# A change to a kernel

A Trainium2 kernel in raw Bass. Each change is traced through the code before it is run; then its result is given, and at the end why.

## The inputs

The reference program's inputs, by name, type and shape:

~~~text
L0_attn_x: float32 [16, 512, 256]
L0_attn_ln0_w: float32 [256]
L0_attn_ln0_b: float32 [256]
L0_attn_ln1_w: float32 [4, 256]
L0_attn_ln1_b: float32 [4, 256]
L0_attn_ln2_w: float32 [4, 256]
L0_attn_ln2_b: float32 [4, 256]
L0_attn_time_decay: float32 [4, 256]
L0_attn_time_first: float32 [4, 256]
L0_attn_tmk: float32 [4, 256]
L0_attn_tmv: float32 [4, 256]
L0_attn_tmr: float32 [4, 256]
L0_attn_Wk: float32 [4, 256, 256]
L0_attn_Wv: float32 [4, 256, 256]
L0_attn_Wr: float32 [4, 256, 256]
L0_attn_Wo: float32 [4, 256, 256]
L0_attn_cmk: float32 [4, 256]
L0_attn_cmr: float32 [4, 256]
L0_attn_Wck: float32 [4, 1024, 256]
L0_attn_Wcv: float32 [4, 256, 1024]
L0_attn_Wcr: float32 [4, 256, 256]
L0_ffn_Wc: float32 [256, 32, 4]
L0_ffn_bc: float32 [32, 4]
L0_ffn_W1: float32 [32, 4, 256, 32]
L0_ffn_b1: float32 [32, 4, 32]
L0_ffn_W2: float32 [32, 4, 256, 32]
L0_ffn_b2: float32 [32, 4, 256]
~~~

## The kernel

This version passes the check below. Lines that stand in the diff are not repeated here, as marked.

~~~python
import concourse.bass as bass
from concourse import mybir
from contextlib import ExitStack
F32 = mybir.dt.float32
ALU = mybir.AluOpType
ACT = mybir.ActivationFunctionType
AX = mybir.AxisListType
P = 128
SEQS, T, C, F = 16, 512, 256, 1024
LAYERS = 4
CB, FB, TT = C // P, F // P, T // P
STEPS = LAYERS * SEQS
EPS = 1e-5
NEG = -1e38
(LN1W, LN1B, LN2W, LN2B, DECAY, FIRST, TMK, TMV, TMR, CMK, CMR) = range(11)
NPAR = 11
G = 32
E_, S_, EF = 32, 4, 32
ES = E_ * S_
CH = 2
CHUNKS = SEQS // CH
CTT = CH * TT
NG = CH * T // G
def rwkv_moe(nc, x_in, ln0, par_in, kvr_in, wo_in, wck_in, wcr_in, wcv_in, ident_in,
             wc_in, bctie_in, w1_in, b1_in, w2_in, b2_in, out):
    outer = ExitStack()
    with outer:
        x = outer.enter_context(nc.sbuf_tensor("x", [P, SEQS, TT, C], F32))
        ident = outer.enter_context(nc.sbuf_tensor("ident", [P, P], F32))
        eps_pow = outer.enter_context(nc.sbuf_tensor("eps_pow", [P, CTT], F32))
# ... lines 31 to 36 stand in the diff
def first_norms(nc, x, ident, eps_pow, x_in, ln0, ident_in):
    ctx = ExitStack()
    with ctx:
        def sb(name, shape):
            return ctx.enter_context(nc.sbuf_tensor(name, shape, F32))
        def sem(name):
            return ctx.enter_context(nc.semaphore(name))
        ln0_sb = sb("ln0_sb", [P, 2, C])
        spare = sb("spare0", [P, 1])
        st = sb("st", [P, TT, 6])
        mv = sb("mv", [P, TT, 2])
        ve = sb("ve", [P, TT])
        rstd = sb("rstd", [P, TT])
        x_loaded = [sem("x_even_loaded"), sem("x_odd_loaded")]
        const_loaded, const_set = sem("const_loaded"), sem("const_set")
        stats_done, aggr_done, var_done, rstd_done, norm_done = (
            sem("stats_done"), sem("aggr_done"), sem("var_done"), sem("rstd_done"), sem("norm_done"))
        scaled = sem("scaled")
        block = ctx.enter_context(nc.Block())
        @block.sync
        def _(sp):
            sp.dma_start(ln0_sb[:], ln0.unsqueeze(0).to_broadcast([P, 2, C])).then_inc(const_loaded, 16)
            sp.dma_start(ident[:], ident_in).then_inc(const_loaded, 16)
            def load(s, odd):
                sp.dma_start(x[:, bass.ds(s, 1), :, :].rearrange("p s t c -> p (s t) c"),
                             x_in[bass.ds(s, 1)].rearrange("s (t p) c -> p (s t) c", p=P)).then_inc(x_loaded[odd], 16)
            load(0, 0)
            load(1, 1)
            with sp.Fori(1, SEQS // 2) as pair:
                for odd in range(2):
                    s = 2 * pair
                    sp.wait_ge(stats_done, 2 * (s + odd) - 3)
                    load(s + odd, odd)
            sp.wait_ge(const_loaded, 32)
        @block.gpsimd
        def _(pool):
            pool.memset(eps_pow[:], -0.5).then_inc(const_set, 1)
            pool.wait_ge(const_set, 1)
            with pool.Fori(0, 2 * SEQS) as n:
                pool.wait_ge(var_done, n + 1)
                pool.tensor_tensor(rstd[:], ve[:], eps_pow[:, 0:TT], ALU.pow).then_inc(rstd_done, 1)
        @block.vector
        def _(dve):
            dve.wait_ge(const_loaded, 32)
            with dve.Fori(0, SEQS // 2) as pair:
                for odd in range(2):
                    s = 2 * pair + odd
                    xs = x[:, bass.ds(s, 1), :, :].rearrange("p s t c -> p (s t) c")
                    held(dve, spare[:], x_loaded[odd], 16 * pair + 16)
                    for r in range(2):
                        if r:
                            held(dve, spare[:], norm_done, 2 * s + 1)
                        for t in range(TT):
                            last = dve.bn_stats(st[:, t, :], xs[:, t, :])
                        last.then_inc(stats_done, 1)
                        held(dve, spare[:], stats_done, 2 * s + r + 1)
                        for t in range(TT):
                            last = dve.bn_aggr(mv[:, t, :], st[:, t, :])
                        last.then_inc(aggr_done, 1)
                        dve.wait_ge(aggr_done, 2 * s + r + 1)
                        dve.tensor_scalar(ve[:], mv[:, :, 1], EPS, None, ALU.add).then_inc(var_done, 1)
                        dve.wait_ge(rstd_done, 2 * s + r + 1)
                        for t in range(TT):
                            last = dve.tensor_scalar(xs[:, t, :], xs[:, t, :], mv[:, t, 0:1], rstd[:, t:t + 1],
                                                     ALU.subtract, ALU.mult)
                        last.then_inc(norm_done, 1)
                    dve.wait_ge(norm_done, 2 * s + 2)
                    dve.tensor_tensor(xs, xs, ln0_sb[:, 0:1, :].to_broadcast([P, TT, C]), ALU.mult).then_inc(scaled, 1)
                    dve.wait_ge(scaled, s + 1)
                    dve.tensor_tensor(xs, xs, ln0_sb[:, 1:2, :].to_broadcast([P, TT, C]), ALU.add)
def layers(nc, x, ident, eps_pow, par_in, kvr_in, wo_in, wck_in, wcr_in, wcv_in):
    ctx = ExitStack()
    with ctx:
        def sb(name, shape):
            return ctx.enter_context(nc.sbuf_tensor(name, shape, F32))
        def sem(name):
            return ctx.enter_context(nc.semaphore(name))
        U = [P, CB, T]
        spare = sb("spare1", [P, 1])
        par = sb("par", [P, NPAR, LAYERS, CB])
        kvr_w = sb("kvr_w", [P, 3, CB, C])
        wo_w = sb("wo_w", [P, CB, C])
        wck_w = sb("wck_w", [P, CB, F])
        wcr_w = sb("wcr_w", [P, CB, C])
        wcv_w = sb("wcv_w", [P, FB, C])
        st = [sb(f"st{a}", [P, TT, 6]) for a in range(2)]
        mv = [sb(f"mv{a}", [P, TT, 2]) for a in range(2)]
        ve = [sb(f"ve{a}", [P, TT]) for a in range(2)]
        rstd = [sb(f"rstd{a}", [P, TT]) for a in range(2)]
        xd = [sb(f"xd{a}", U) for a in range(2)]
        h = [sb(f"h{a}", [P, CB, T + 1]) for a in range(2)]
        xk, xv, xr = sb("xk", U), sb("xv", U), sb("xr", U)
        xk2, xr2 = sb("xk2", U), sb("xr2", U)
        kf = sb("kf", [P, FB, T])
        th2 = sb("th2", [P, TT * C])
        k_sb, v_sb, th = sb("k_sb", U), sb("v_sb", U), sb("th", U)
        pp = sb("pp", [P, CB, T + 1])
        aa = sb("aa", [P, CB, T + 1])
        bb = sb("bb", [P, CB, T + 1])
        e1b, e2b = sb("e1b", U), sb("e2b", U)
        nd = sb("nd", U)
        e12 = sb("e12", [P, 2, CB, T])
        m1, rw = sb("m1", U), sb("rw", U)
        pairs = [ctx.enter_context(nc.psum_tensor(f"pair{a}", [P, 2, 512], F32)) for a in range(4)]
        par_loaded, par_exp, par_ready = sem("par_loaded"), sem("par_exp"), sem("par_ready")
        edges = sem("edges")
        kvr_loaded, wo_loaded, ck_loaded, cv_loaded = sem("kvr_loaded"), sem("wo_loaded"), sem("ck_loaded"), sem("cv_loaded")
        stats = [sem("stats1"), sem("stats2")]
        aggr = [sem("aggr1"), sem("aggr2")]
        var = [sem("var1"), sem("var2")]
        rs = [sem("rstd1_ready"), sem("rstd2_ready")]
        xn = [sem("xn1"), sem("xn2")]
        tr = [sem("tr1"), sem("tr2")]
        hs = [sem("h1_ready"), sem("h2_ready")]
        ds_ = [sem("d1_ready"), sem("d2_ready")]
        mixed1, mixed2 = sem("mixed1"), sem("mixed2")
        k_done, v_done, r_done = sem("k_done"), sem("v_done"), sem("r_done")
        k_copied, v_copied, th_ready = sem("k_copied"), sem("v_copied"), sem("th_ready")
        pp_ready, e1_arg, e2_arg = sem("pp_ready"), sem("e1_arg"), sem("e2_arg")
        nd_ready, e12_arg, e12_ready = sem("nd_ready"), sem("e12_arg"), sem("e12_ready")
        e1b_ready, e2b_ready, ev_ready = sem("e1b_ready"), sem("e2b_ready"), sem("ev_ready")
        states = sem("states")
        m1_ready, m2_ready, m3_ready = sem("m1_ready"), sem("m2_ready"), sem("m3_ready")
        num_ready, den_ready, ln_ready, rden_ready = sem("num_ready"), sem("den_ready"), sem("ln_ready"), sem("rden_ready")
        gated, rw_ready = sem("gated"), sem("rw_ready")
        wo_done, x_mid = sem("wo_done"), sem("x_mid")
        cr_done, th2_ready = sem("cr_done"), sem("th2_ready")
        ck_done, relu_done, kf_ready = sem("ck_done"), sem("relu_done"), sem("kf_ready")
        cv_done, gated2, x_done = sem("cv_done"), sem("gated2"), sem("x_done")
# ... lines 166 to 172 stand in the diff
        def seq(n):
            return x[:, bass.ds(n % SEQS, 1), :, :].rearrange("p s t c -> p (s t) c")
        def col(which, n, cb):
            return par[:, which, bass.ds(n // SEQS, 1), cb]
# ... lines 177 to 194 stand in the diff
                for j, m in enumerate(blocks):
                    for cb in range(CB):
                        last = pe.matmul(pair[:, j, :], w[:, cb, m * P:(m + 1) * P], inp[:, cb, :],
                                         start=cb == 0, stop=cb == CB - 1)
                last.then_inc(done, 1)
            def token_major(pair, inp, w, nb, done):
                for t in range(TT):
                    for b in range(nb):
                        last = pe.matmul(pair[:, t // 2, (t % 2) * C:(t % 2 + 1) * C], inp[:, b, t * P:(t + 1) * P],
# ... lines 204 to 210 stand in the diff
                        last = pe.transpose(pair[:, cb, t * P:(t + 1) * P], xt[:, t, cb * P:(cb + 1) * P], ident[:])
                last.then_inc(tr[a], 1)
# ... lines 213 to 354 stand in the diff
                    power(0, i + 1)
                    diff(0, i + 1)
            power(0, 0)
            diff(0, 0)
            pipeline(pool, step)
        @block.vector
        def _(dve):
            def norm_stats(a, n):
                xs = seq(n)
                for t in range(TT):
                    last = dve.bn_stats(st[a][:, t, :], xs[:, t, :])
                last.then_inc(stats[a], 1)
                held(dve, spare[:], stats[a], n + 1)
# ... lines 368 to 379 stand in the diff
                last.then_inc(xn[a], 1)
            def mix(dst, a, which, n, ready):
                for cb in range(CB):
                    last = dve.scalar_tensor_tensor(dst[:, cb, :], xd[a][:, cb, :], col(which, n, cb), h[a][:, cb, 0:T],
# ... lines 384 to 392 stand in the diff
            def step(i, now, prev, nxt):
# ... lines 394 to 406 stand in the diff
                    last.then_inc(pp_ready, 1)
# ... lines 408 to 483 stand in the diff
            mix1(0, False)
            pipeline(dve, step)
def experts(nc, x, ident, eps_pow, x_in, wc_in, bctie_in, w1_in, b1_in, w2_in, b2_in, out):
    ctx = ExitStack()
    with ctx:
        def sb(name, shape):
            return ctx.enter_context(nc.sbuf_tensor(name, shape, F32))
        def sem(name):
            return ctx.enter_context(nc.semaphore(name))
        spare = sb("spare2", [P, 1])
        wc = sb("wc", [P, CB, ES])
        bct = sb("bct", [P, 1 + T])
        w1 = sb("w1", [P, CB, ES, EF])
        w2 = sb("w2", [P, E_, C])
        b1 = sb("b1", [P, E_])
        b2 = sb("b2", [P, C])
        st, mv = sb("st_e", [P, CTT, 6]), sb("mv_e", [P, CTT, 2])
        ve, rstd = sb("ve_e", [P, CTT]), sb("rstd_e", [P, CTT])
        xo = sb("xo", [P, CTT, C])
        xnT = sb("xnT", [P, CB, T])
        lg = sb("lg", [P, CH, T])
        gmax = sb("gmax", [P, CH, T // G])
        pT = sb("pT", [P, 2, ES])
        big = sb("big", [P, CB * ES * NG])
        perm_x = big[:].rearrange("p (cb es n) -> p cb es n", cb=CB, es=ES)
        res_t = big[:].rearrange("p (n cb es) -> p n cb es", cb=CB, es=ES)
        inner = sb("inner", [P, E_, NG])
        res = sb("res", [P, 2, C])
        ps_lg = ctx.enter_context(nc.psum_tensor("ps_lg", [P, 2, 512], F32))
        ps_a = ctx.enter_context(nc.psum_tensor("ps_a", [P, 4, 512], F32))
        ps_o = ctx.enter_context(nc.psum_tensor("ps_o", [P, 2, 512], F32))
        loaded, xo_loaded, x1_done = sem("loaded"), sem("xo_loaded"), sem("x1_done")
        stats, aggr, var, rs, xn = sem("stats_e"), sem("aggr_e"), sem("var_e"), sem("rs_e"), sem("xn_e")
        trd, xT, lgd, lgs, gm, perm = sem("trd"), sem("xT"), sem("lgd"), sem("lgs"), sem("gm"), sem("perm")
        pTd, pTc, gat, gatc = sem("pTd"), sem("pTc"), sem("gat"), sem("gatc")
        w1d, b1d, inn = sem("w1d"), sem("b1d"), sem("inn")
        w2d, resT, rtd, rc, od, fin, stored = (sem("w2d"), sem("resT"), sem("rtd"), sem("rc"), sem("od"), sem("fin"),
                                               sem("stored"))
        block = ctx.enter_context(nc.Block())
        def rows(c):
            return x[:, bass.ds(c * CH, CH), :, :].rearrange("p s t c -> p (s t) c")
        W1G = 16
        W2E = 512 // (CB * NG)
        @block.sync
# ... lines 528 to 573 stand in the diff
                            es = (q * W1G + e) * S_ + s
                            for cb in range(CB):
                                last = pe.matmul(ps_a[EF * s:EF * s + EF, q, e * NG:(e + 1) * NG], w1[:, cb, es, :],
                                                 perm_x[:, cb, es, :], start=cb == 0, stop=cb == CB - 1,
                                                 tile_position=(0, EF * s))
                    last.then_inc(w1d, 1)
# ... lines 580 to 587 stand in the diff
                                last = pe.matmul(ps_a[:, s, (j * CB + cb) * NG:(j * CB + cb + 1) * NG],
                                                 w2[EF * s:EF * s + EF, q * W2E + j, cb * P:(cb + 1) * P],
                                                 inner[EF * s:EF * s + EF, q * W2E + j, :], start=True, stop=True,
                                                 tile_position=(EF * s, 0))
# ... lines 592 to 633 stand in the diff
                    last = dve.bn_stats(st[:, t, :], xs[:, t, :])
                last.then_inc(stats, 1)
                held(dve, spare[:], stats, c + 1)
# ... lines 637 to 678 stand in the diff
                            ps_a[:, s, :].rearrange("p (e cb n) -> p e cb n", e=W2E, cb=CB))
# ... lines 680 to 692 stand in the diff
    from concourse.bass_utils import run_bass_kernel_spmd
    a = {n: np.asarray(v) for n, v in inputs.items()}
    f = np.float32
    def cols(v):
        return v.reshape(LAYERS, CB, P).transpose(2, 0, 1)
    def rows(v, nb):
        l, o, i = v.shape
        return v.transpose(0, 2, 1).reshape(l, nb, P, o).transpose(0, 2, 1, 3).reshape(l, P, nb * o)
    L0 = {n[8:]: v for n, v in a.items() if n.startswith("L0_attn_")}
    names = ["ln1_w", "ln1_b", "ln2_w", "ln2_b", "time_decay", "time_first", "tmk", "tmv", "tmr", "cmk", "cmr"]
    arrays = {
        "x_in": L0["x"],
        "ln0": np.stack([L0["ln0_w"], L0["ln0_b"]]),
        "par_in": np.stack([cols(L0[n]) for n in names], axis=1),
        "kvr_in": np.concatenate([rows(L0[n], CB) for n in ("Wk", "Wv", "Wr")], axis=2),
        "wo_in": rows(L0["Wo"], CB),
        "wck_in": rows(L0["Wck"], CB),
        "wcr_in": rows(L0["Wcr"], CB),
        "wcv_in": rows(L0["Wcv"], FB),
        "ident_in": np.eye(P, dtype=f),
        "wc_in": a["L0_ffn_Wc"].reshape(CB, P, ES).transpose(1, 0, 2),
        "bctie_in": np.concatenate([a["L0_ffn_bc"].reshape(ES, 1),
                                    np.broadcast_to(np.tile(np.linspace(0.0, 1e-6, G, dtype=f), T // G), (ES, T))], axis=1),
        "w1_in": a["L0_ffn_W1"].reshape(ES, CB, P, EF).transpose(2, 1, 0, 3),
        "b1_in": a["L0_ffn_b1"].transpose(1, 2, 0).reshape(S_ * EF, E_),
        "w2_in": a["L0_ffn_W2"].transpose(1, 3, 0, 2).reshape(S_ * EF, E_, C),
        "b2_in": a["L0_ffn_b2"].reshape(ES, C),
    }
    nc = bacc.Bacc("TRN2", target_bir_lowering=False, num_devices=1)
    args = {}
    for n, v in arrays.items():
        arrays[n] = v = np.ascontiguousarray(v)
        args[n] = nc.dram_tensor(n, v.shape, mybir.dt.from_np(v.dtype), kind="ExternalInput").ap()
    args["out"] = nc.dram_tensor("out", (SEQS, T, C), F32, kind="ExternalOutput").ap()
    rwkv_moe(nc, **args)
    r = run_bass_kernel_spmd(nc, [arrays], core_ids=[0])
    return r.results[0]["out"]
~~~

## The check

Each version is built for the chip and then run in the instruction-level simulator with its race detector on. The run must end, and the outputs must be finite and agree with the reference within bounds. A version can fail by a data race, a semaphore race, a deadlock, NaN or inf, wrong values, a read of memory that it has not written, or a refusal by the build. The simulator fills memory that was never written with NaN and refuses most reads of bytes that still belong to an earlier tile. The race detector takes semaphore waits and drains, with what follows from them, as order. Queue order serves between TensorE's matmuls and transposes, except in the row-tile case below; on another engine it does not order a compute instruction's write after an earlier compute instruction's read, whatever the distance. It also counts as data races, when nothing orders them, two engines on one PSUM bank and 32-partition quadrant, reads included; two matmuls from different row tiles of one tiling mode into one bank and quadrant; and two Pool instructions in which different Q7 cores both read or both write the same 16 partitions, the cores being counted from each operand's start partition. A wait on an engine's compute instruction covers its earlier compute instructions. Most reads of SBUF or PSUM bytes last written under another tensor's name are refused, padding included.

## Change 1, to the kernel above

~~~diff
--- before.py
+++ after.py
@@ -31,6 +31,9 @@
         first_norms(nc, x, ident, eps_pow, x_in, ln0, ident_in)
         layers(nc, x, ident, eps_pow, par_in, kvr_in, wo_in, wck_in, wcr_in, wcv_in)
         experts(nc, x, ident, eps_pow, x_in, wc_in, bctie_in, w1_in, b1_in, w2_in, b2_in, out)
+def need(engine, sem, count):
+    if not isinstance(count, int) or count > 0:
+        engine.wait_ge(sem, count)
 def held(dve, spare, sem, count):
     dve.wait_ge(sem, count)
     dve.memset(spare, 0.0)
@@ -166,7 +169,8 @@
         block = ctx.enter_context(nc.Block())
         def pipeline(engine, step):
             step(0, True, False, True)
-            with engine.Fori(1, STEPS - 1) as i:
+            step(1, True, True, True)
+            with engine.Fori(2, STEPS - 1) as i:
                 step(i, True, True, True)
             step(STEPS - 1, True, True, False)
             step(STEPS, False, True, False)
@@ -177,18 +181,21 @@
         @block.sync
         def _(sp):
             sp.dma_start(par[:], par_in).then_inc(par_loaded, 16)
-            with sp.Fori(0, LAYERS) as l:
+            def load(l):
                 def layer(t):
                     return t[bass.ds(l, 1)].rearrange("l p n -> (l p) n")
-                sp.wait_ge(r_done, SEQS * l)
+                need(sp, r_done, SEQS * l)
                 sp.dma_start(kvr_w[:].rearrange("p a b c -> p (a b c)"), layer(kvr_in)).then_inc(kvr_loaded, 16)
-                sp.wait_ge(wo_done, SEQS * l)
+                need(sp, wo_done, SEQS * l)
                 sp.dma_start(wo_w[:].rearrange("p b c -> p (b c)"), layer(wo_in)).then_inc(wo_loaded, 16)
-                sp.wait_ge(ck_done, 4 * SEQS * l)
+                need(sp, ck_done, 4 * SEQS * l)
                 sp.dma_start(wcr_w[:].rearrange("p b c -> p (b c)"), layer(wcr_in)).then_inc(ck_loaded, 16)
                 sp.dma_start(wck_w[:].rearrange("p b c -> p (b c)"), layer(wck_in)).then_inc(ck_loaded, 16)
-                sp.wait_ge(cv_done, SEQS * l)
+                need(sp, cv_done, SEQS * l)
                 sp.dma_start(wcv_w[:].rearrange("p b c -> p (b c)"), layer(wcv_in)).then_inc(cv_loaded, 16)
+            load(0)
+            with sp.Fori(1, LAYERS) as l:
+                load(l)
         @block.tensor
         def _(pe):
             def channel_major(pair, w, inp, blocks, done):
@@ -204,7 +211,7 @@
                                          w[:, b, :], start=b == 0, stop=b == nb - 1)
                 last.then_inc(done, 1)
             def transposes(pair, a, n):
-                pe.wait_ge(xn[a], n + 1)
+                need(pe, xn[a], n + 1)
                 xt = xd[a][:].rearrange("p a b -> p (a b)").rearrange("p (t c) -> p t c", t=TT)
                 for cb in range(CB):
                     for t in range(TT):
@@ -213,142 +220,142 @@
             def step(i, now, prev, nxt):
                 m = i - 1
                 if now:
-                    pe.wait_ge(kvr_loaded, 16 * (i // SEQS) + 16)
+                    need(pe, kvr_loaded, 16 * (i // SEQS) + 16)
                     if prev:
-                        pe.wait_ge(relu_done, 4 * m)
-                        pe.wait_ge(k_copied, i)
-                    pe.wait_ge(mixed1, 3 * i + 1)
+                        need(pe, relu_done, 4 * m)
+                        need(pe, k_copied, i)
+                    need(pe, mixed1, 3 * i + 1)
                     channel_major(pairs[0], kvr_w[:, 0], xk, range(CB), k_done)
-                    pe.wait_ge(mixed1, 3 * i + 2)
+                    need(pe, mixed1, 3 * i + 2)
                     channel_major(pairs[1], kvr_w[:, 1], xv, range(CB), v_done)
                     if prev:
-                        pe.wait_ge(x_done, m)
-                        pe.wait_ge(th_ready, i)
-                    pe.wait_ge(mixed1, 3 * i + 3)
+                        need(pe, x_done, m)
+                        need(pe, th_ready, i)
+                    need(pe, mixed1, 3 * i + 3)
                     channel_major(pairs[2], kvr_w[:, 2], xr, range(CB), r_done)
                 if prev:
                     transposes(pairs[3], 1, m)
                     if now:
-                        pe.wait_ge(k_copied, i + 1)
+                        need(pe, k_copied, i + 1)
                     else:
-                        pe.wait_ge(relu_done, 4 * m)
-                    pe.wait_ge(ck_loaded, 32 * (m // SEQS) + 32)
-                    pe.wait_ge(mixed2, 2 * m + 1)
+                        need(pe, relu_done, 4 * m)
+                    need(pe, ck_loaded, 32 * (m // SEQS) + 32)
+                    need(pe, mixed2, 2 * m + 1)
                     token_major(pairs[0], xr2, wcr_w, CB, cr_done)
-                    pe.wait_ge(mixed2, 2 * m + 2)
+                    need(pe, mixed2, 2 * m + 2)
                     if now:
-                        pe.wait_ge(v_copied, i + 1)
+                        need(pe, v_copied, i + 1)
                     channel_major(pairs[1], wck_w, xk2, (0, 1), ck_done)
                     if now:
-                        pe.wait_ge(th_ready, i + 1)
+                        need(pe, th_ready, i + 1)
                     else:
-                        pe.wait_ge(x_done, m)
+                        need(pe, x_done, m)
                     channel_major(pairs[2], wck_w, xk2, (2, 3), ck_done)
                     channel_major(pairs[3], wck_w, xk2, (4, 5), ck_done)
-                    pe.wait_ge(th2_ready, m + 1)
+                    need(pe, th2_ready, m + 1)
                     channel_major(pairs[0], wck_w, xk2, (6, 7), ck_done)
                 if nxt:
                     if prev:
-                        pe.wait_ge(relu_done, 4 * m + 1)
+                        need(pe, relu_done, 4 * m + 1)
                     elif now:
-                        pe.wait_ge(v_copied, i + 1)
+                        need(pe, v_copied, i + 1)
                     transposes(pairs[1], 0, i + 1)
                 if prev:
-                    pe.wait_ge(cv_loaded, 16 * (m // SEQS) + 16)
-                    pe.wait_ge(kf_ready, 4 * m + 4)
+                    need(pe, cv_loaded, 16 * (m // SEQS) + 16)
+                    need(pe, kf_ready, 4 * m + 4)
                     token_major(pairs[2], kf, wcv_w, FB, cv_done)
                 if now:
-                    pe.wait_ge(wo_loaded, 16 * (i // SEQS) + 16)
-                    pe.wait_ge(rw_ready, i + 1)
+                    need(pe, wo_loaded, 16 * (i // SEQS) + 16)
+                    need(pe, rw_ready, i + 1)
                     token_major(pairs[3], rw, wo_w, CB, wo_done)
             transposes(pairs[1], 0, 0)
             pipeline(pe, step)
         @block.scalar
         def _(act):
             def affine(pair, a, n, ready):
-                act.wait_ge(tr[a], n + 1)
+                need(act, tr[a], n + 1)
                 if a:
-                    act.wait_ge(mixed2, 2 * n)
+                    need(act, mixed2, 2 * n)
                 else:
-                    act.wait_ge(mixed1, 3 * n)
+                    need(act, mixed1, 3 * n)
                 wi, bi = (LN2W, LN2B) if a else (LN1W, LN1B)
                 for cb in range(CB):
                     last = act.activation(h[a][:, cb, 1:], pair[:, cb, :], ACT.Identity,
                                           bias=col(bi, n, cb), scale=col(wi, n, cb))
                 last.then_inc(ready, 1)
             def relu(m, j):
-                act.wait_ge(ck_done, 4 * m + j + 1)
+                need(act, ck_done, 4 * m + j + 1)
                 if not j:
-                    act.wait_ge(cv_done, m)
+                    need(act, cv_done, m)
                 act.activation(kf[:, 2 * j:2 * j + 2, :], pairs[(j + 1) % 4][:], ACT.Relu).then_inc(relu_done, 1)
             def step(i, now, prev, nxt):
                 m = i - 1
                 if now:
-                    act.wait_ge(k_done, i + 1)
+                    need(act, k_done, i + 1)
                     if prev:
-                        act.wait_ge(rw_ready, i)
+                        need(act, rw_ready, i)
                     act.activation(k_sb[:], pairs[0][:], ACT.Identity).then_inc(k_copied, 1)
-                    act.wait_ge(v_done, i + 1)
+                    need(act, v_done, i + 1)
                     act.activation(v_sb[:], pairs[1][:], ACT.Identity).then_inc(v_copied, 1)
                 if prev:
                     affine(pairs[3], 1, m, hs[1])
                 if now:
-                    act.wait_ge(r_done, i + 1)
+                    need(act, r_done, i + 1)
                     act.activation(th[:], pairs[2][:], ACT.Tanh, scale=0.5).then_inc(th_ready, 1)
                 if prev:
-                    act.wait_ge(cr_done, m + 1)
-                    act.wait_ge(x_done, m)
+                    need(act, cr_done, m + 1)
+                    need(act, x_done, m)
                     act.activation(th2[:], pairs[0][:].rearrange("p a b -> p (a b)"), ACT.Tanh, scale=0.5)\
                        .then_inc(th2_ready, 1)
                 if now:
-                    act.wait_ge(e1_arg, i + 1)
+                    need(act, e1_arg, i + 1)
                     for cb in range(CB):
                         last = act.activation(e1b[:, cb, :], e1b[:, cb, :], ACT.Exp, bias=col(DECAY, i, cb))
                     last.then_inc(e1b_ready, 1)
-                    act.wait_ge(e2_arg, i + 1)
+                    need(act, e2_arg, i + 1)
                     act.activation(e2b[:], e2b[:], ACT.Exp).then_inc(e2b_ready, 1)
                 if prev:
                     relu(m, 0)
                 if now:
-                    act.wait_ge(e12_arg, 2 * i + 2)
+                    need(act, e12_arg, 2 * i + 2)
                     act.activation(e12[:], e12[:], ACT.Exp).then_inc(e12_ready, 1)
                 if prev:
                     relu(m, 1)
                     relu(m, 2)
                     relu(m, 3)
                 if now:
-                    act.wait_ge(den_ready, i + 1)
+                    need(act, den_ready, i + 1)
                     den = e12[:, 0]
                     act.activation(den, den, ACT.Ln).then_inc(ln_ready, 1)
-                    act.wait_ge(ln_ready, i + 1)
+                    need(act, ln_ready, i + 1)
                     act.activation(den, den, ACT.Exp, scale=-1.0).then_inc(rden_ready, 1)
                 if nxt:
                     affine(pairs[1], 0, i + 1, hs[0])
-            act.wait_ge(par_loaded, 16)
+            need(act, par_loaded, 16)
             act.activation(par[:, DECAY], par[:, DECAY], ACT.Exp).then_inc(par_exp, 1)
-            act.wait_ge(par_ready, 1)
-            act.wait_ge(edges, 5)
+            need(act, par_ready, 1)
+            need(act, edges, 5)
             affine(pairs[1], 0, 0, hs[0])
             pipeline(act, step)
         @block.gpsimd
         def _(pool):
             def power(a, n):
-                pool.wait_ge(var[a], n + 1)
+                need(pool, var[a], n + 1)
                 pool.tensor_tensor(rstd[a][:], ve[a][:], eps_pow[:, 0:TT], ALU.pow).then_inc(rs[a], 1)
             def diff(a, n):
-                pool.wait_ge(hs[a], n + 1)
+                need(pool, hs[a], n + 1)
                 pool.tensor_tensor(xd[a][:], h[a][:, :, 1:], h[a][:, :, 0:T], ALU.subtract).then_inc(ds_[a], 1)
             def step(i, now, prev, nxt):
                 m = i - 1
                 if prev:
                     power(1, m)
                 if now:
-                    pool.wait_ge(pp_ready, i + 1)
+                    need(pool, pp_ready, i + 1)
                     pool.tensor_tensor(e1b[:], pp[:, :, 0:T], pp[:, :, 1:], ALU.subtract).then_inc(e1_arg, 1)
                 if prev:
                     diff(1, m)
                     for j in range(4):
-                        pool.wait_ge(relu_done, 4 * m + j + 1)
+                        need(pool, relu_done, 4 * m + j + 1)
                         pool.tensor_tensor(kf[:, 2 * j:2 * j + 2, :], kf[:, 2 * j:2 * j + 2, :],
                                            kf[:, 2 * j:2 * j + 2, :], ALU.mult).then_inc(kf_ready, 1)
                 if nxt:
@@ -368,12 +375,12 @@
                 for t in range(TT):
                     last = dve.bn_aggr(mv[a][:, t, :], st[a][:, t, :])
                 last.then_inc(aggr[a], 1)
-                dve.wait_ge(aggr[a], n + 1)
+                need(dve, aggr[a], n + 1)
                 dve.tensor_scalar(ve[a][:], mv[a][:, :, 1], EPS, None, ALU.add).then_inc(var[a], 1)
             def normalise(a, n):
                 xs = seq(n)
                 xt = xd[a][:].rearrange("p a b -> p (a b)").rearrange("p (t c) -> p t c", t=TT)
-                dve.wait_ge(rs[a], n + 1)
+                need(dve, rs[a], n + 1)
                 for t in range(TT):
                     last = dve.tensor_scalar(xt[:, t, :], xs[:, t, :], mv[a][:, t, 0:1], rstd[a][:, t:t + 1],
                                              ALU.subtract, ALU.mult)
@@ -384,9 +391,9 @@
                                                     ALU.mult, ALU.add)
                 last.then_inc(ready, 1)
             def mix1(n, used):
-                dve.wait_ge(ds_[0], n + 1)
+                need(dve, ds_[0], n + 1)
                 if used:
-                    dve.wait_ge(r_done, n)
+                    need(dve, r_done, n)
                 mix(xk, 0, TMK, n, mixed1)
                 mix(xv, 0, TMV, n, mixed1)
                 mix(xr, 0, TMR, n, mixed1)
@@ -394,13 +401,13 @@
                 m = i - 1
                 if prev:
                     xs = seq(m)
-                    dve.wait_ge(wo_done, m + 1)
+                    need(dve, wo_done, m + 1)
                     pair = pairs[3][:].rearrange("p a (b c) -> p (a b) c", c=C)
                     dve.scalar_tensor_tensor(xs, pair, 0.5, xs, ALU.mult, ALU.add).then_inc(x_mid, 1)
                     held(dve, spare[:], x_mid, m + 1)
                     norm_stats(1, m)
                 if now:
-                    dve.wait_ge(k_copied, i + 1)
+                    need(dve, k_copied, i + 1)
                     for cb in range(CB):
                         last = dve.tensor_tensor_scan(pp[:, cb, 1:], col(DECAY, i, cb).to_broadcast([P, T]), k_sb[:, cb, :],
                                                       NEG, ALU.add, ALU.max)
@@ -408,76 +415,76 @@
                 if prev:
                     normalise(1, m)
                 if now:
-                    dve.wait_ge(pp_ready, i + 1)
+                    need(dve, pp_ready, i + 1)
                     dve.tensor_tensor(e2b[:], k_sb[:], pp[:, :, 1:], ALU.subtract).then_inc(e2_arg, 1)
                     for cb in range(CB):
                         last = dve.scalar_tensor_tensor(nd[:, cb, :], k_sb[:, cb, :], col(FIRST, i, cb), pp[:, cb, 0:T],
                                                         ALU.add, ALU.subtract)
                     last.then_inc(nd_ready, 1)
-                    dve.wait_ge(nd_ready, i + 1)
+                    need(dve, nd_ready, i + 1)
                     dve.tensor_scalar(e12[:, 0], nd[:], -1.0, 0.0, ALU.mult, ALU.min).then_inc(e12_arg, 1)
                     dve.tensor_scalar(e12[:, 1], nd[:], 0.0, None, ALU.min).then_inc(e12_arg, 1)
                 if prev:
-                    dve.wait_ge(ds_[1], m + 1)
+                    need(dve, ds_[1], m + 1)
                     if now:
                         pass
-                    dve.wait_ge(ck_done, 4 * m)
+                    need(dve, ck_done, 4 * m)
                     mix(xr2, 1, CMR, m, mixed2)
                     mix(xk2, 1, CMK, m, mixed2)
                 if now:
-                    dve.wait_ge(e2b_ready, i + 1)
-                    dve.wait_ge(v_copied, i + 1)
-                    dve.wait_ge(e12_arg, 2 * i + 2)
+                    need(dve, e2b_ready, i + 1)
+                    need(dve, v_copied, i + 1)
+                    need(dve, e12_arg, 2 * i + 2)
                     dve.tensor_tensor(nd[:], e2b[:], v_sb[:], ALU.mult).then_inc(ev_ready, 1)
-                    dve.wait_ge(e1b_ready, i + 1)
+                    need(dve, e1b_ready, i + 1)
                     for cb in range(CB):
                         last = dve.tensor_tensor_scan(bb[:, cb, 1:], e1b[:, cb, :], e2b[:, cb, :], 0.0, ALU.mult, ALU.add)
                     last.then_inc(states, 1)
-                    dve.wait_ge(ev_ready, i + 1)
+                    need(dve, ev_ready, i + 1)
                     for cb in range(CB):
                         last = dve.tensor_tensor_scan(aa[:, cb, 1:], e1b[:, cb, :], nd[:, cb, :], 0.0, ALU.mult, ALU.add)
                     last.then_inc(states, 1)
-                    dve.wait_ge(e12_ready, i + 1)
+                    need(dve, e12_ready, i + 1)
                     dve.tensor_tensor(v_sb[:], v_sb[:], e12[:, 1], ALU.mult).then_inc(m2_ready, 1)
-                    dve.wait_ge(states, 2 * i + 2)
+                    need(dve, states, 2 * i + 2)
                     dve.tensor_tensor(m1[:], aa[:, :, 0:T], e12[:, 0], ALU.mult).then_inc(m1_ready, 1)
                     dve.tensor_tensor(e12[:, 0], bb[:, :, 0:T], e12[:, 0], ALU.mult).then_inc(m3_ready, 1)
-                    dve.wait_ge(m1_ready, i + 1)
-                    dve.wait_ge(m2_ready, i + 1)
+                    need(dve, m1_ready, i + 1)
+                    need(dve, m2_ready, i + 1)
                     dve.tensor_tensor(m1[:], m1[:], v_sb[:], ALU.add).then_inc(num_ready, 1)
-                    dve.wait_ge(m3_ready, i + 1)
+                    need(dve, m3_ready, i + 1)
                     dve.tensor_tensor(e12[:, 0], e12[:, 0], e12[:, 1], ALU.add).then_inc(den_ready, 1)
                 if nxt:
                     norm_stats(0, i + 1)
                 if now:
-                    dve.wait_ge(th_ready, i + 1)
-                    dve.wait_ge(num_ready, i + 1)
+                    need(dve, th_ready, i + 1)
+                    need(dve, num_ready, i + 1)
                     dve.scalar_tensor_tensor(m1[:], th[:], 1.0, m1[:], ALU.add, ALU.mult).then_inc(gated, 1)
                 if nxt:
                     normalise(0, i + 1)
                 if now:
-                    dve.wait_ge(rden_ready, i + 1)
-                    dve.wait_ge(gated, i + 1)
+                    need(dve, rden_ready, i + 1)
+                    need(dve, gated, i + 1)
                     if prev:
-                        dve.wait_ge(wo_done, i)
+                        need(dve, wo_done, i)
                     dve.tensor_tensor(rw[:], m1[:], e12[:, 0], ALU.mult).then_inc(rw_ready, 1)
                 if nxt:
                     mix1(i + 1, True)
                 if prev:
                     xs = seq(m)
-                    dve.wait_ge(cv_done, m + 1)
-                    dve.wait_ge(th2_ready, m + 1)
+                    need(dve, cv_done, m + 1)
+                    need(dve, th2_ready, m + 1)
                     t2 = th2[:].rearrange("p (t c) -> p t c", t=TT)
                     pair = pairs[2][:].rearrange("p a (b c) -> p (a b) c", c=C)
                     dve.scalar_tensor_tensor(t2, t2, 1.0, pair, ALU.add, ALU.mult).then_inc(gated2, 1)
-                    dve.wait_ge(gated2, m + 1)
+                    need(dve, gated2, m + 1)
                     dve.scalar_tensor_tensor(xs, t2, 0.5, xs, ALU.mult, ALU.add).then_inc(x_done, 1)
             for a in range(2):
                 dve.memset(h[a][:, :, 0:1], 0.0).then_inc(edges, 1)
             dve.memset(pp[:, :, 0:1], NEG).then_inc(edges, 1)
             dve.memset(aa[:, :, 0:1], 0.0).then_inc(edges, 1)
             dve.memset(bb[:, :, 0:1], 0.0).then_inc(edges, 1)
-            dve.wait_ge(par_exp, 1)
+            need(dve, par_exp, 1)
             dve.tensor_scalar(par[:, DECAY], par[:, DECAY], -1.0, None, ALU.mult).then_inc(par_ready, 1)
             norm_stats(0, 0)
             normalise(0, 0)
@@ -528,46 +535,52 @@
         def _(sp):
             for dst, src in ((wc, wc_in), (bct, bctie_in), (w1, w1_in), (b1, b1_in), (w2, w2_in), (b2, b2_in)):
                 sp.dma_start(dst[:], src).then_inc(loaded, 16)
-            with sp.Fori(0, CHUNKS) as c:
-                sp.wait_ge(gat, CTT * c)
+            def chunk(c):
+                need(sp, gat, CTT * c)
                 sp.dma_start(xo[:], x_in[bass.ds(c * CH, CH)].rearrange("s (t p) c -> p (s t) c", p=P)).then_inc(xo_loaded, 16)
-                sp.wait_ge(fin, CTT * c + CTT)
+                need(sp, fin, CTT * c + CTT)
                 sp.dma_start(out[bass.ds(c * CH, CH)].rearrange("s (t p) c -> p (s t) c", p=P), rows(c)).then_inc(stored, 16)
-            sp.wait_ge(stored, 16 * CHUNKS)
+            chunk(0)
+            with sp.Fori(1, CHUNKS) as c:
+                chunk(c)
+            need(sp, stored, 16 * CHUNKS)
         @block.gpsimd
         def _(pool):
-            with pool.Fori(0, CHUNKS) as c:
-                pool.wait_ge(var, c + 1)
+            def chunk(c):
+                need(pool, var, c + 1)
                 pool.tensor_tensor(rstd[:], ve[:], eps_pow[:, 0:CTT], ALU.pow).then_inc(rs, 1)
+            chunk(0)
+            with pool.Fori(1, CHUNKS) as c:
+                chunk(c)
         @block.tensor
         def _(pe):
-            pe.wait_ge(loaded, 96)
-            with pe.Fori(0, CHUNKS) as c:
-                pe.wait_ge(xn, c + 1)
+            need(pe, loaded, 96)
+            def chunk(c):
+                need(pe, xn, c + 1)
                 for s in range(CH):
                     n = CH * c + s
-                    pe.wait_ge(lgs, n)
+                    need(pe, lgs, n)
                     for cb in range(CB):
                         for t in range(TT):
                             last = pe.transpose(ps_lg[:, cb, t * P:(t + 1) * P], xo[:, s * TT + t, cb * P:(cb + 1) * P], ident[:])
                     last.then_inc(trd, 1)
-                    pe.wait_ge(xT, n + 1)
+                    need(pe, xT, n + 1)
                     for cb in range(CB):
                         last = pe.matmul(ps_lg[:, 0, :], wc[:, cb, :], xnT[:, cb, :], start=cb == 0, stop=cb == CB - 1)
                     last.then_inc(lgd, 1)
-                pe.wait_ge(perm, c + 1)
+                need(pe, perm, c + 1)
                 for t in range(CTT):
                     n = CTT * c + t
-                    pe.wait_ge(pTc, n)
+                    need(pe, pTc, n)
                     pe.transpose(ps_lg[:, 1, 0:P], lg[:, t // TT, (t % TT) * P:(t % TT + 1) * P], ident[:]).then_inc(pTd, 1)
-                    pe.wait_ge(pTc, n + 1)
-                    pe.wait_ge(gatc, n)
+                    need(pe, pTc, n + 1)
+                    need(pe, gatc, n)
                     for g in range(P // G):
                         for cb in range(CB):
                             last = pe.matmul(ps_a[:, g, cb * ES:(cb + 1) * ES], xo[G * g:G * g + G, t, cb * P:(cb + 1) * P],
                                              pT[G * g:G * g + G, 0, :], start=True, stop=True, tile_position=(G * g, 0))
                     last.then_inc(gat, 1)
-                pe.wait_ge(gatc, CTT * c + CTT)
+                need(pe, gatc, CTT * c + CTT)
                 for q in range(E_ // W1G):
                     for e in range(W1G):
                         for s in range(S_):
@@ -580,8 +593,8 @@
                 for q in range(E_ // W2E):
                     n = E_ // W2E * c + q
                     if q == 0:
-                        pe.wait_ge(inn, c + 1)
-                    pe.wait_ge(resT, n)
+                        need(pe, inn, c + 1)
+                    need(pe, resT, n)
                     for j in range(W2E):
                         for s in range(S_):
                             for cb in range(CB):
@@ -592,42 +605,48 @@
                     last.then_inc(w2d, 1)
                 for g in range(NG):
                     n = NG * c + g
-                    pe.wait_ge(rc, n)
+                    need(pe, rc, n)
                     if g == 0:
-                        pe.wait_ge(resT, E_ // W2E * (c + 1))
+                        need(pe, resT, E_ // W2E * (c + 1))
                     for cb in range(CB):
                         last = pe.transpose(ps_lg[:, 1, cb * P:(cb + 1) * P], res_t[:, g, cb, :], ident[:])
                     last.then_inc(rtd, 1)
-                    pe.wait_ge(rc, n + 1)
+                    need(pe, rc, n + 1)
                     t, gg = g // 4, g % 4
                     if gg == 0:
-                        pe.wait_ge(fin, CTT * c + t)
+                        need(pe, fin, CTT * c + t)
                     m = pe.matmul(ps_o[G * gg:G * gg + G, 0, 0:C], lg[:, t // TT, ((t % TT) * 4 + gg) * G:((t % TT) * 4 + gg + 1) * G],
                                   res[:, 0, :], start=True, stop=True, tile_position=(0, G * gg))
                     m.then_inc(od, 1)
+            chunk(0)
+            with pe.Fori(1, CHUNKS) as c:
+                chunk(c)
         @block.scalar
         def _(act):
-            with act.Fori(0, CHUNKS) as c:
+            def chunk(c):
                 for s in range(CH):
                     n = CH * c + s
-                    act.wait_ge(trd, n + 1)
-                    act.wait_ge(lgd, n)
+                    need(act, trd, n + 1)
+                    need(act, lgd, n)
                     act.activation(xnT[:], ps_lg[:], ACT.Identity).then_inc(xT, 1)
                 for t in range(CTT):
                     n = CTT * c + t
-                    act.wait_ge(gat, n + 1)
+                    need(act, gat, n + 1)
                     if t == 0:
-                        act.wait_ge(rtd, NG * c)
+                        need(act, rtd, NG * c)
                     for cb in range(CB):
                         last = act.activation(perm_x[:, cb, :, 4 * t:4 * t + 4],
                                               ps_a[:, :, cb * ES:(cb + 1) * ES].rearrange("p g es -> p es g"), ACT.Identity)
                     last.then_inc(gatc, 1)
+            chunk(0)
+            with act.Fori(1, CHUNKS) as c:
+                chunk(c)
         @block.vector
         def _(dve):
-            dve.wait_ge(loaded, 96)
-            with dve.Fori(0, CHUNKS) as c:
+            need(dve, loaded, 96)
+            def chunk(c):
                 xs = rows(c)
-                dve.wait_ge(xo_loaded, 16 * c + 16)
+                need(dve, xo_loaded, 16 * c + 16)
                 dve.tensor_tensor(xs, xs, xo[:], ALU.add).then_inc(x1_done, 1)
                 held(dve, spare[:], x1_done, c + 1)
                 for t in range(CTT):
@@ -637,42 +656,42 @@
                 for t in range(CTT):
                     last = dve.bn_aggr(mv[:, t, :], st[:, t, :])
                 last.then_inc(aggr, 1)
-                dve.wait_ge(aggr, c + 1)
+                need(dve, aggr, c + 1)
                 dve.tensor_scalar(ve[:], mv[:, :, 1], EPS, None, ALU.add).then_inc(var, 1)
-                dve.wait_ge(rs, c + 1)
+                need(dve, rs, c + 1)
                 for t in range(CTT):
                     last = dve.tensor_scalar(xo[:, t, :], xs[:, t, :], mv[:, t, 0:1], rstd[:, t:t + 1], ALU.subtract, ALU.mult)
                 last.then_inc(xn, 1)
                 for s in range(CH):
                     n = CH * c + s
-                    dve.wait_ge(lgd, n + 1)
+                    need(dve, lgd, n + 1)
                     if s == 0:
-                        dve.wait_ge(od, NG * c)
+                        need(dve, od, NG * c)
                     dve.scalar_tensor_tensor(lg[:, s, :], ps_lg[:, 0, :], bct[:, 0:1], bct[:, 1:], ALU.add, ALU.add)\
                        .then_inc(lgs, 1)
-                    dve.wait_ge(lgs, n + 1)
+                    need(dve, lgs, n + 1)
                     l3 = lg[:, s, :].rearrange("p (n t) -> p n t", t=G)
                     dve.tensor_reduce(gmax[:, s, :], l3, AX.X, ALU.max).then_inc(gm, 1)
-                    dve.wait_ge(gm, n + 1)
+                    need(dve, gm, n + 1)
                     last = dve.tensor_tensor(l3, l3, gmax[:, s, :].unsqueeze(2).to_broadcast([P, T // G, G]), ALU.is_equal)
                 last.then_inc(perm, 1)
                 for t in range(CTT):
                     n = CTT * c + t
-                    dve.wait_ge(pTd, n + 1)
-                    dve.wait_ge(gat, n)
+                    need(dve, pTd, n + 1)
+                    need(dve, gat, n)
                     dve.tensor_copy(pT[:, 0, :], ps_lg[:, 1, 0:P]).then_inc(pTc, 1)
                 for q in range(E_ // W1G):
                     n = E_ // W1G * c + q
-                    dve.wait_ge(w1d, n + 1)
+                    need(dve, w1d, n + 1)
                     i3 = inner[:, q * W1G:(q + 1) * W1G, :]
                     dve.tensor_tensor(i3, ps_a[:, q, :].rearrange("p (e n) -> p e n", e=W1G),
                                       b1[:, q * W1G:(q + 1) * W1G].unsqueeze(2).to_broadcast([P, W1G, NG]), ALU.add)\
                        .then_inc(b1d, 1)
-                dve.wait_ge(b1d, E_ // W1G * (c + 1))
+                need(dve, b1d, E_ // W1G * (c + 1))
                 dve.tensor_scalar(inner[:], inner[:], 0.0, None, ALU.max).then_inc(inn, 1)
                 for q in range(E_ // W2E):
                     n = E_ // W2E * c + q
-                    dve.wait_ge(w2d, n + 1)
+                    need(dve, w2d, n + 1)
                     for s in range(S_):
                         last = dve.tensor_copy(
                             res_t[:, :, :, q * W2E * S_ + s:(q + 1) * W2E * S_:S_].rearrange("p n cb e -> p e cb n"),
@@ -680,13 +699,16 @@
                     last.then_inc(resT, 1)
                 for g in range(NG):
                     n = NG * c + g
-                    dve.wait_ge(rtd, n + 1)
-                    dve.wait_ge(od, n)
+                    need(dve, rtd, n + 1)
+                    need(dve, od, n)
                     dve.tensor_tensor(res[:, 0, :], ps_lg[:, 1, 0:C], b2[:], ALU.add).then_inc(rc, 1)
                     if g % 4 == 3:
                         t = g // 4
-                        dve.wait_ge(od, n + 1)
+                        need(dve, od, n + 1)
                         dve.tensor_tensor(xs[:, t, :], xs[:, t, :], ps_o[:, 0, 0:C], ALU.add).then_inc(fin, 1)
+            chunk(0)
+            with dve.Fori(1, CHUNKS) as c:
+                chunk(c)
 def kernel(**inputs):
     import numpy as np
     import concourse.bacc as bacc
~~~

### Trace

1. Hunks in order.
- Hunk 1 adds `need`, which emits `wait_ge` unless the count is a Python int of 0 or less.
- `pipeline`: `step(1, True, True, True)` is peeled and the loop becomes `Fori(2, STEPS - 1)`.
- `layers` sync: the loop body becomes `load(l)`, called for 0 and then in `Fori(1, LAYERS)`. It touches kvr_w, wo_w, wck_w, wcr_w, wcv_w and their semaphores.
- `layers` tensor, scalar, gpsimd, vector: `wait_ge` becomes `need`, with counts and positions kept.
- `experts`, five engines: the chunk body becomes `chunk(c)`, run for 0 and then in `Fori(1, CHUNKS)`; waits become `need`. No buffer, bank, shape, increment or tile position changes.

2. `need` itself. `if not isinstance(count, int) or count > 0`: a loop register expression is not a Python int, so the wait is emitted. A static positive count is also emitted. Only static counts of 0 or below vanish. Could a vanished wait have ordered anything? `wait_ge(sem, 0)` is met by a semaphore at its start value, before any increment, so no producer is implied. Dropping it removes no edge.

3. Name scope. `need` is at module level, before the three phases' code runs. Its parameter `sem` shadows nothing outside its own body, while the local `sem(name)` factories stay intact. No printed local is called `need`. The engine is passed first in each call: sp, pe, act, pool, dve, matching the block they stand in.

4. Pipeline trip count. STEPS = 4 * 16 = 64. Before: 0, then 1..62, then 63, 64. After: 0, 1, then 2..62, then 63, 64. Each step occurs once, in the same order. All engines that call `pipeline` share this function, so their increments still match.

5. Tensor queue at i = 1, m = 0. `need(pe, relu_done, 4 * m)` has count 0 and is dropped; `need(pe, k_copied, i)` has count 1 and remains, which guards pairs[0] against the matmul of k for step 1. pairs[2] had `x_done, m` = 0 dropped, but `th_ready, i` = 1 remains and covers the Tanh read of step 0. Is there an x_done reader of pairs[2] before? Step 0 has `prev` False, so no cv product existed yet. At i = 2, m = 1 the register forms give relu_done 4, k_copied 2, x_done 1, as before.

6. The rest of tensor step 1. `transposes(pairs[3], 1, 0)` needs xn[1] at 1, emitted. The DVE raises xn[1] in `normalise(1, 0)` after `wo_done` 1 and its read of pairs[3] at x_mid, so that bank pair is ordered. mixed2 counts are 1 and 2, v_copied 2, th_ready 2, th2_ready 1, relu_done 1: all positive and kept. At i = 64, `relu_done, 4 * m` is 252 and `x_done, m` is 63, static and positive, kept.

7. Scalar queue. For `affine(…, 1, 0)`, mixed2 at 0 is dropped; nobody has read h[1] before. `affine(pairs[1], 0, 0)` drops mixed1 at 0; the edge column is covered by `edges` 5. `relu(0, 0)` drops cv_done 0, and no cv product has read kf yet. `th2` in step 1 drops x_done 0, and th2 has had no user. At m = 1 the second uses wait for mixed2 2, cv_done 1, x_done 1.

8. Vector queue. `mix1(0, False)` waits for ds_[0] at 1. In step 1, `ck_done, 4 * m` is 0 and dropped: xk2 and xr2 have no earlier reader. `wo_done, i` = 1 remains before rw is rewritten. At m = 1 ck_done 4 protects xk2. `mix1(i + 1, True)` in step 0 has r_done 1 and in step 1 has r_done 2, kept. The `held` calls use counts of at least 1 and are unchanged, so statistics read by the next instruction keep their fence.

9. Indices with Python ints. `seq(2)` gives `bass.ds(2, 1)`, and `col` gives `bass.ds(0, 1)`; step(0), step(63) and step(64) already built such static slices. This form is exercised, and each slice lies within 16 sequences or 4 layers.

10. Weight loads. load(0) emits five DMAs with no capacity waits: the buffers are fresh in this phase. `layer(kvr_in)` with l = 0 slices one layer and merges `(l p)`, the same bytes as the loop's first trip. l = 1 waits r_done 16, wo_done 16, ck_done 64, cv_done 16; l = 3 waits 48, 48, 192, 48. Could sp block on l = 1 before something it owes? Layer 0 is fully issued first, so steps 0..15 can complete and raise the counts. ck_done is raised four times per step, so 64 is reached at step 16, whose kvr wait of 32 needs only the r_done 16 load. There is no cycle, and the sequence of issues is unchanged.

11. Experts counts. CHUNKS = 8, CTT = 8, NG = 32, E_ // W1G = 2, W2E = 512 / 64 = 8, so four w2 rounds. Chunk 0 drops gat 0 on sp; lgs 0, pTc 0, gatc 0, resT 0, rc 0, fin 0 on pe; lgd 0 and rtd 0 on act; od 0 and gat 0 on dve. All were already met. Within chunk 0 nonzero ones remain, such as lgs 1 at s = 1, pTc n for n = 1..7, gatc 8, inn 1, resT 1..3, then resT 4 and rc 1..31.

12. Does chunk 1 get its cross-chunk waits? They are register forms: sp gat 8 before xo is reloaded, pe lgs 2, act rtd 32 before perm_x overwrites the res_t bytes in big, dve od 32 before lg is rewritten, pe fin 8 before ps_o. All are emitted, at the values the old second trip had. Chunk 7 ends with sp at fin 64 and stored 128.

13. Cross-engine PSUM use in chunk 0. The first ps_lg transpose follows xn 1. xnT is read by act after trd 1, and the logits matmul overwrites bank 0 only after xT 1. dve reads after lgd 1, and the next transpose waits lgs 1. ps_a row-tile products write separate banks by g and s; the column-tile w1 products use q banks with tile positions unchanged. Each read-then-rewrite pair keeps a positive wait.

14. Indentation and closures. `def chunk(c):` stands at the old `with` indentation, so the unprinted middle lines at the same depth belong to it. `last`, `n`, `t`, `xs` are assigned inside. On sp, `need(sp, stored, 16 * CHUNKS)` stays outside. The vector `chunk(0)` and loop follow the final `fin` statement. DMA slices `x_in[bass.ds(0, 2)]` merge `(s t)` since 4 tiles of 128 rows fill one 512-row sequence.

15. Space and legality. No tensor or semaphore is added. Program text grows by one body per engine, and such growth affects fetch time only. The new static operands name the same addresses as the first trip.

16. Forecast. The riskiest new access is the unguarded weight and buffer use in the peeled trips, notably step 1's matmul into pairs[0]; it is closed by `need(pe, k_copied, i)` at 1. Every dropped wait had count 0. The run should match the earlier version in order and values. A small doubt remains for unprinted lines.

Verdict before the run: it passes the check (chance of passing: 95 in 100).

### Result

The version passed the check.

## Why change 1 passed

A near version deadlocked:

~~~text
DeadlockException: Deadlock detected!
simulate(): machine quiescent with 42 timeline(s) still parked — deadlock:
  core 0 I-1760: parked on SemWait { wait: SyncWait { sync_type: semaphore, id: 197, ant_name: Some("fin"), wait_mode: sem_ge_imm, wait_value: Some(8), wait_reg: None }, receive_overhead_ns: 0 }
  core 0 I-1792: parked on SemWait { wait: SyncWait { sync_type: semaphore, id: 176, ant_name: Some("var_e"), wait_mode: sem_ge_imm, wait_value: Some(1), wait_reg: None }, receive_overhead_ns: 35 }
[cut]
~~~

From that version to this one:

~~~diff
--- before.py
+++ after.py
@@ -707,4 +707,7 @@
                         need(dve, od, n + 1)
                         dve.tensor_tensor(xs[:, t, :], xs[:, t, :], ps_o[:, 0, 0:C], ALU.add).then_inc(fin, 1)
+            chunk(0)
+            with dve.Fori(1, CHUNKS) as c:
+                chunk(c)
 def kernel(**inputs):
     import numpy as np
~~~

The change moves each engine's chunk loop body of `experts` into `def chunk(c):`. A function body emits nothing until it is called, so every engine needs both the peeled call and the loop. The Vector block is the easiest to leave without them. Its body is long, and its calls come only after the statement that raises `fin`. The lines that keep it right are `chunk(0)`, `with dve.Fori(1, CHUNKS) as c:` and `chunk(c)`.

The near version lacks exactly those three lines. Its Vector queue in `experts` then holds only the wait on `loaded`. Nothing raises `var`, so Pool's `need(pool, var, c + 1)` parks at 1, which is the message's `var_e` with `wait_value: Some(1)`. Nothing raises `fin` either, so the sync queue parks at `CTT * c + CTT` = 8 for chunk 0, the message's `fin` at 8.

With the calls present, chunks 0 to 7 each run once on every engine, in the old order. `need` leaves out only waits whose count is a static 0, which a semaphore at its start value already meets. Counts built from a loop register are always emitted. The rule comes from the code, and the message confirms it.

The trace in hindsight. The forecast was right. Step 14 decided it: it found the Vector `chunk(0)` and its loop after the final `fin` statement. Steps 2, 11 and 12 close the other risk, that a needed wait was dropped: the zero counts, and the register counts of chunk 1 (gat 8, lgs 2, rtd 32, od 32, fin 8), recount correctly. Step 15 is false in "Program text grows by one body per engine": Tensor, Scalar, Vector and Pool each gain an extra `step` and an extra `chunk`, and sync gains a `load` and a `chunk`, so two each. Its "affects fetch time only" had no support shown. Step 13 is false in "xnT is read by act after trd 1": Scalar reads `ps_lg` and writes `xnT` there, and the logits matmul reads `xnT` after xT 1; the waits it names are right. Step 14 placed unprinted middle lines inside `chunk` by indentation. The pass settles the doubt about unprinted lines for the simulator only; nothing was run on a chip.

To carry over. When a loop body is moved into a function in order to peel its first trip, check on every engine that the function is called for the peeled trip and again in the loop, and that the two cover the old range once. Then check that each wait left out had a static count of 0.
